# A change to a kernel

A Trainium2 kernel in raw Bass. Each change is traced through the code before it is run; then its result is given, and at the end why.

## The inputs

From the reference program:

~~~python
kernel_name = 'mk_macaron_d1_jaxref_r8_3c3bdf'
~~~

The reference program's inputs, by name, type and shape:

~~~text
L0_attn_x: float32 [1, 1024, 256]
L0_attn_Wq: float32 [256, 256]
L0_attn_bq: float32 [256]
L0_attn_Wk: float32 [256, 64]
L0_attn_bk: float32 [64]
L0_attn_Wv: float32 [256, 64]
L0_attn_bv: float32 [64]
L0_attn_Wo: float32 [256, 256]
L0_attn_bo: float32 [256]
L0_ffn_gate_w: float32 [16, 256]
L0_ffn_sgate_w: float32 [1, 256]
L0_ffn_w13: float32 [16, 352, 256]
L0_ffn_w2: float32 [16, 256, 176]
L0_ffn_shared_gate_up_w: float32 [1408, 256]
L0_ffn_shared_down_w: float32 [256, 704]
~~~

## The kernel

This version passes the check below. Parts that the changes do not touch are left out, as marked.

~~~python
import concourse.bass as bass
from concourse import mybir
from contextlib import ExitStack
F32, F16, BF16, I32 = mybir.dt.float32, mybir.dt.float16, mybir.dt.bfloat16, mybir.dt.int32
ALU, ACT, AX = mybir.AluOpType, mybir.ActivationFunctionType, mybir.AxisListType
P = 128
T, D = 1024, 256
TT = T // P
KC = D // P
NE, FE, FS = 16, 176, 704
TOPK = 4
FEXP = NE * FE
MX = FEXP // P
MT = -(-(FEXP + FS) // P)
FR = FEXP + FS - (MT - 1) * P
assert 2 * FR == P
NS = MT - MX
NX = T * 4 // P + NE - 1
FB = FE - P
WGU = 2 * KC * FE
WE_N = 2 * WGU + 4 * D
# ... lines 22 to 27 stand in the diff
NC = 2
CH = T // NC
TPC = TT // NC
NH, NKV, HD = 32, 8, 8
GQ = NH // NKV
QW, KW = NH * HD, NKV * HD
QKV = QW + 2 * KW
ROW = 32
GLO = P // ROW
GHI = NKV // GLO
EPS = 1e-5
WS = 64.0
NEG = -1.0e30
SCALE = HD ** -0.5
RING = 3
ORDER = (2, 3, 7, 6, 5, 4, 1, 0)
# ... lines 44 to 67 left out
    n, last = 0, None
# ... lines 69 to 82 left out
        kind, t = e[0], e[1]
# ... lines 84 to 114 left out
    free, done, ring, events, at = [0.0] * 4, {}, [0.0] * RING, [], [0] * 4
    def start(e):
        ops, after = work(e)
# ... lines 118 to 134 left out
        for engine, cost in work(e)[0]:
# ... lines 136 to 148 left out
    jobs = [("S", s) for s in range(NS)]
# ... lines 150 to 160 left out
def build(nc, x_in, w_in, gate_in, qkvo_in, bias_in, rope_in, ident_in, mask_in, out):
    ctx = ExitStack()
    with ctx:
        def sb(name, shape, dt):
            return ctx.enter_context(nc.sbuf_tensor(name, shape, dt))
        def sem(name):
# ... lines 167 to 174 stand in the diff
        W_ex = sb("W_ex", [P, NE, WE_N], F16)
        gate_f = sb("gate_f", [P, KC, NG], F32)
        gate_h = sb("gate_h", [P, 2, KC, NG], F16)
        qkvo_h = sb("qkvo_h", [P, 2, KC, QKV + D], F16)
        bias = sb("bias", [P, QKV + D], F32)
        rope = sb("rope", [P, 2, TT, HD], F32)
        ident = sb("ident", [P, P], F32)
# ... lines 182 to 192 stand in the diff
        xgT = R2[:, 0:512].bitcast(F16).rearrange("p (s n) -> p s n", s=2)
        hTe = R2[:, 512:896].bitcast(F16).rearrange("p (s n) -> p s n", s=2)
        h_hl = R2[:, 896:1280].bitcast(F16).rearrange("p (s a n) -> p s a n", s=2, a=2)
        sg_e = R2[:, 1280:1632].rearrange("p (s n) -> p s n", s=2)
        h_e = R2[:, 1632:1984].rearrange("p (s n) -> p s n", s=2)
# ... lines 198 to 213 stand in the diff
        vals = sb("vals", [P, TT, NKV, 32], F32)
        qkv = sb("qkv", [P, 2, QKV], F32)
        rot_a = sb("rot_a", [P, 2, QW + KW], F32)
        maskf = rot_a[:, 0, 0:2 * P].rearrange("p (a n) -> p a n", a=2)
        rot_b = sb("rot_b", [P, 2, QW + KW], F32)
# ... lines 219 to 231 stand in the diff
        tab_e = o_tok[0:1, 32:80].bitcast(I32)
        tab_r = o_tok[0:1, 80:128].bitcast(I32)
# ... lines 234 to 243 left out
        den = sb("den", [P, TT, 2], F32)
        rden = sb("rden", [P, TT, 2], F32)
# ... lines 246 to 259 stand in the diff
        s_w = [sem(f"s_w{i}") for i in range(NST)]
        s_dve = sem("s_dve")
        s_pool = sem("s_pool")
        s_iota = sem("s_iota")
        s_whi = sem("s_whi")
        s_wlo = sem("s_wlo")
# ... lines 266 to 277 left out
        s_sel = sem("s_sel")
        s_rank = sem("s_rank")
# ... lines 280 to 286 stand in the diff
        s_sg = [sem(f"s_sg{c}") for c in range(NC)]
        s_v = [sem(f"s_v{c}") for c in range(NC)]
# ... lines 289 to 291 left out
        s_shared = sem("s_shared")
        s_xg = [sem(f"s_xg{i}") for i in range(8)]
# ... lines 294 to 298 left out
        s_hhie = sem("s_hhie")
        s_hloe = sem("s_hloe")
# ... lines 301 to 309 stand in the diff
        s_ready = sem("s_ready")
        s_xb = sem("s_xb")
# ... lines 312 to 326 left out
        NK = TT * TOPK
        jobs = staging_jobs()
# ... lines 329 to 333 left out
        x_bank, gu_bank, h_bank, y_bank = bank[2:4], bank[0:2], bank[4:6], bank[6:8]
        def filled(eng, e):
            eng.wait_ge(s_fill[turn[e] % RING], turn[e] // RING + 1)
            return ring_bank[turn[e] % RING]
        def taken(eng, e):
# ... lines 339 to 344 stand in the diff
            kind, i = jobs[j]
            src = stage[:, j % NST, :]
# ... lines 347 to 350 left out
            if kind == "P":
                out = []
                for half in range(2):
                    tile = src[:, half * 2 * D:(half + 1) * 2 * D].rearrange("p (u k n) -> p k u n", u=2, k=KC)
                    for e, f, c, n in expert_spans(i + half):
                        to = W_ex[:, e, part * WGU:(part + 1) * WGU].rearrange("p (k u f) -> p k u f", k=KC, u=2)
                        out += [(to[:, k, :, f:f + n], tile[:, k, :, c:c + n]) for k in range(KC)]
                return out
            rows, off = (P, OFF_A) if kind == "A" else (64 + FB, OFF_B)
            return [(W_ex[0:rows, NG_E * i:NG_E * (i + 1), off + part * D:off + (part + 1) * D],
                     src[0:rows].rearrange("p (e n) -> p e n", e=NG_E))]
        def jobs_of_position(s, c):
            counts = (1, 1, 2, 2, 2, 2, 2, 2, 3, 3, 3, 3)
            first = 1 + sum(counts[:2 * s + c])
# ... lines 365 to 393 stand in the diff
                    sp.wait_ge(s_pad, 16 * NE * (f + 1))
# ... lines 395 to 419 stand in the diff
                if t == TPC - 1:
# ... lines 421 to 443 stand in the diff
                nc.gpsimd.iota(e_row[:], pattern=[[CAP, NE]], base=1, channel_multiplier=0,
                               allow_small_or_imprecise_dtypes=True)
                nc.gpsimd.iota(step128[:], pattern=[[P, TT]], base=0, channel_multiplier=0,
# ... lines 447 to 464 stand in the diff
                    nc.gpsimd.tensor_tensor(x_hl[:, t, 1, :], xn[:, t, :], x_hl[:, t, 0, :],
                                            ALU.subtract).then_inc(s_xl[0], 1)
            def scatter(f):
                pool.wait_ge(s_slot, f + 1)
                pool.wait_ge(s_xl[0], (2 * f + 1) * TPC)
                pool.wait_ge(s_xl[1], (2 * f + 1) * TPC)
                for t in range(TT):
# ... lines 472 to 495 stand in the diff
                taken(pool, ("pj", t))
                if t >= 2:
# ... lines 498 to 500 left out
                nc.gpsimd.tensor_tensor(ra.rearrange("p (h d) -> p h d", d=HD),
                                        qkv[:, t % 2, 0:QW + KW].rearrange("p (h d) -> p h d", d=HD),
                                        cos, ALU.mult).then_inc(s_pool, 1)
                pool.wait_ge(s_pool, 3 + t)
                pool.wait_ge(s_swap, t + 1)
                nc.gpsimd.tensor_tensor(ra, ra, rot_b[:, t % 2], ALU.add).then_inc(s_rot, 1)
            pool.wait_ge(s_xn, 2 * TT)
            for t in range(TT):
# ... lines 509 to 516 stand in the diff
                act.wait_ge(s_w[j % NST], 16 * loads_up_to(j))
                parts = job_parts(j, 0)
# ... lines 519 to 524 stand in the diff
                    half = slice(h * TPC, h * TPC + tiles)
                    nc.scalar.activation(sd[:, half], mv[:, half, 1], ACT.Sqrt).then_inc(s_sd, 1)
                def high_part(t):
                    act.wait_ge(s_xn, r * TT + t + 1)
                    nc.scalar.activation(x_hl[:, t, 0, :], xn[:, t, :], ACT.Copy).then_inc(s_xh, 1)
                def evacuate(t):
                    act.wait_ge(s_xps, r * TT + t + 1)
                    ps = bank[t % 4][:, 0:256].bitcast(F16).rearrange("p (a k n) -> p a k n", a=2, k=KC)
                    nc.scalar.activation(xT[:, :, :, t * P:(t + 1) * P], ps, ACT.Copy).then_inc(s_xT, 1)
# ... lines 534 to 560 left out
            def tokens_out(n):
# ... lines 562 to 564 left out
                nc.scalar.activation(xgT[:, n % 2, :], x_bank[n % 2][:, 0:256].bitcast(F16),
                                     ACT.Copy).then_inc(s_xgT, 1)
            def silu_expert(n):
# ... lines 568 to 570 left out
                nc.scalar.activation(sg_e[:, n % 2, :], gu_bank[n % 2][:, 0:FE], ACT.Silu,
                                     scale=1.0 / WS).then_inc(s_sge, 1)
            def high_expert(n):
                act.wait_ge(s_he, n + 1)
# ... lines 575 to 585 stand in the diff
                for s in range(NS):
                    for c in range(NC):
# ... lines 588 to 592 left out
                for s in range(-1, NX + 2):
                    n = f * NX + s
                    if s + 1 < NX:
# ... lines 596 to 603 stand in the diff
            ffn(0)
            layer_norm(1)
            for e in events:
                kind, t = e[0], e[1]
                if kind == "sp":
                    act.wait_ge(s_rot, t + 1)
                    if t == 0:
                        act.wait_ge(s_ready, 2)
# ... lines 612 to 615 left out
                    nc.scalar.activation(kaug[:, t].rearrange("p h (a d) -> p h a d", d=HD)[:, :, 0:2, :],
                                         k.to_broadcast([P, NKV, 2, HD]), ACT.Copy).then_inc(s_qkhi, 1)
                elif kind == "kx":
                    ps = filled(act, e)[:, 0:P].bitcast(F16).rearrange("p (a n) -> p a n", a=GHI)
                    for g in range(GLO):
                        rows = slice(ROW * g, ROW * (g + 1))
# ... lines 622 to 629 stand in the diff
                elif kind == "q2":
                    ps = filled(act, e)[:, 0:GQ * P // 2].bitcast(F16)
                    nc.scalar.activation(qT2[:, t % 4].rearrange("p a n -> p (a n)"), ps,
                                         ACT.Copy).then_inc(free_of(e), 1)
# ... lines 634 to 658 left out
        def _(dve):
            chain = [0]
            def link(ins):
                chain[0] += 1
                ins.then_inc(s_dve, 1)
                dve.wait_ge(s_dve, chain[0])
            def layer_norm(r):
                def statistics(h):
                    tiles = range(h * TPC, (h + 1) * TPC) if r < 2 else ORDER[-2:]
                    for t in tiles:
# ... lines 669 to 675 stand in the diff
                    link(ins)
                    for t in tiles:
# ... lines 678 to 680 left out
                    nc.vector.tensor_scalar(var, var, EPS, None, ALU.add).then_inc(s_var, 1)
                def normalise(t):
                    if t == 0 or (t == TPC and r < 2):
                        h = t // TPC
                        dve.wait_ge(s_sd, 2 * r + h + 1)
                        half = slice(t, t + TPC if r < 2 else TT)
# ... lines 687 to 689 left out
                def low_part(t):
                    dve.wait_ge(s_xh, r * TT + t + 1)
                    nc.vector.tensor_tensor(x_hl[:, t, 1, :], xn[:, t, :], x_hl[:, t, 0, :],
                                            ALU.subtract).then_inc(s_xl[1], 1)
                statistics(0)
                if r == 0:
                    dve.wait_ge(s_const, N_CONST)
                    nc.vector.tensor_copy(ident16[:], ident[:]).then_inc(s_ident, 1)
# ... lines 698 to 704 stand in the diff
                    normalise(t)
                    if t > TPC:
                        low_part(t - 1)
                low_part(TT - 1)
            def router(f):
# ... lines 710 to 726 left out
                link(nc.vector.memset(top[:, :, TOPK:8], -1.0))
                for t in range(TT):
# ... lines 729 to 735 stand in the diff
                link(nc.vector.scalar_tensor_tensor(out=keys, in0=rest[:, :, 0:NE], scalar=0.0, in1=keys,
                                                    op0=ALU.is_lt, op1=ALU.mult))
            def slots(f):
                dve.wait_ge(s_rank, f + 1)
                ins = nc.vector.tensor_copy(rank, bank[7][:, 0:(TT + 1) * NE])
                ins.then_inc(s_rank_read, 1)
                dve.wait_ge(s_rank_read, f + 1)
                if f == 0:
                    dve.wait_ge(s_iota, 1)
                chosen(key, e_row[:])
                for t in range(TT):
                    ins = nc.vector.max(key8[:, t, :], key[:, t, :])
                link(ins)
                nc.vector.tensor_scalar(slot[:], key8[:, :, 0:TOPK], -1.0, None, ALU.add).then_inc(s_slot, 1)
            def tables(f):
                count = rank[:, TT * NE:(TT + 1) * NE]
                link(nc.vector.tensor_tensor(over, count.unsqueeze(2).to_broadcast([P, NE, TT]),
                                             step128[:].unsqueeze(1).to_broadcast([P, NE, TT]), ALU.is_gt))
# ... lines 754 to 792 stand in the diff
                    ins = nc.vector.scalar_tensor_tensor(out=to, in0=src, scalar=WS, in1=hi, op0=ALU.mult,
                                                         op1=ALU.subtract)
                ins.then_inc(s_wlo, 1)
            def gated(f, s, c):
                n, rows = f * NS + s, FR if s == NS - 1 else P
# ... lines 798 to 803 left out
            def low(f, s, c):
                n, rows = f * NS + s, FR if s == NS - 1 else P
# ... lines 806 to 814 left out
            def gated_expert(n):
# ... lines 816 to 818 left out
                nc.vector.scalar_tensor_tensor(out=h_e[:, n % 2, :], in0=gu_bank[n % 2][:, FE:2 * FE], scalar=1.0 / WS,
                                               in1=sg_e[:, n % 2, :], op0=ALU.mult, op1=ALU.mult).then_inc(s_he, 1)
            def hidden_out(n):
                dve.wait_ge(s_hp, n + 1)
                if n >= 2:
                    dve.wait_ge(s_ye, n - 1)
                nc.vector.tensor_copy(hTe[:, n % 2, :], h_bank[n % 2][:, 0:192].bitcast(F16)).then_inc(s_hTe, 1)
            def low_expert(n):
# ... lines 827 to 880 stand in the diff
            nc.vector.scalar_tensor_tensor(out=gate_h[:, 1], in0=gate_f[:], scalar=WS, in1=gate_h[:, 0],
# ... lines 882 to 888 stand in the diff
                if kind == "va":
# ... lines 890 to 895 left out
                elif kind == "pj":
                    ps = filled(dve, e)
# ... lines 898 to 955 left out
                elif kind == "f2a":
                    dve.wait_ge(s_ohi, t + 1)
                    nc.vector.tensor_tensor(o_hl[:, 1], o_tok[:], o_hl[:, 0], ALU.subtract).then_inc(s_olo, 1)
                elif kind == "f3":
                    ps = filled(dve, e)
                    t = ORDER[t]
                    dve.wait_ge(s_xb, t + 1)
                    nc.vector.scalar_tensor_tensor(out=x_res[:, t, :], in0=ps[:, 0:D], scalar=1.0 / WS,
                                                   in1=x_res[:, t, :], op0=ALU.mult,
# ... lines 965 to 971 stand in the diff
                n = 0
# ... lines 973 to 978 left out
            def layer_norm(r, tiles=range(TT)):
                for t in tiles:
# ... lines 981 to 983 left out
                    ps = bank[t % 4][:, 0:256].bitcast(F16)
# ... lines 985 to 1002 left out
            def down(f, s, c):
                rows = FR if s == NS - 1 else P
# ... lines 1005 to 1011 left out
            def tokens(n):
                pe.wait_ge(s_xg[n % 8], 16 * (n // 8 + 1))
                if n >= 2:
# ... lines 1015 to 1021 stand in the diff
                if f == 0 and s < NE and s % NG_E == 0:
                    pe.wait_ge(s_wlo, group_jobs[s // NG_E])
# ... lines 1024 to 1032 left out
            def hidden(n):
# ... lines 1034 to 1036 left out
                ps = h_bank[n % 2][:, 0:192].bitcast(F16)
# ... lines 1038 to 1042 left out
                ins.then_inc(s_hp, 1)
            def expert_down(f, s, e):
# ... lines 1045 to 1051 stand in the diff
                o, h = y_bank[n % 2][:, 0:D], hTe[:, n % 2, :]
                nc.tensor.matmul(o, h[:, 0:P], rows(0, OFF_A), start=True, stop=False)
# ... lines 1054 to 1056 left out
                nc.tensor.matmul(o, h[0:FB, 2 * P:3 * P], rows(1, OFF_B, FB), start=False,
                                 stop=True).then_inc(s_ye, 1)
# ... lines 1059 to 1249 left out
    after = np.triu(np.full((P, P), NEG, f32), 1)
# ... lines 1251 to 1259 left out
~~~

## The check

Each version is built for the chip and then run in the instruction-level simulator with its race detector on. The run must end, and the outputs must be finite and agree with the reference within bounds. A version can fail by a data race, a semaphore race, a deadlock, NaN or inf, wrong values, a read of memory that it has not written, or a refusal by the build. The simulator fills memory that was never written with NaN and refuses most reads of bytes that still belong to an earlier tile.

## Change 1, to the kernel above

~~~diff
--- before.py
+++ after.py
@@ -22,6 +22,7 @@
 OFF_A, OFF_B = 2 * WGU, 2 * WGU + 2 * D
 NST = 4
 CAP = T + P
+XR = D + NE + 2
 NG_E = 4
 WC = 3 * D
 NG = NE + 1
@@ -167,8 +168,9 @@
             return ctx.enter_context(nc.semaphore(name))
         psum = ctx.enter_context(nc.psum_tensor("psum", [P, 8 * 512], F32))
         bank = [psum[:, 512 * i:512 * (i + 1)] for i in range(8)]
-        xg_dram = nc.dram_tensor("xg_dram", (NE * CAP, 2 * D), F16).ap()
-        y_dram = [nc.dram_tensor(f"y_dram{f}", (NX * P, D), F32).ap() for f in range(2)]
+        xg_dram = nc.dram_tensor("xg_dram", (NE * CAP + P, XR), F32).ap()
+        pad_dram = nc.dram_tensor("pad_dram", (P, XR), F32).ap()
+        acc_dram = [[nc.dram_tensor(f"acc_dram{f}{a}", (T + P, D), F32).ap() for a in range(2)] for f in range(2)]
         x_res = sb("x_res", [P, TT, D], F32)
         xT = sb("xT", [P, 2, KC, T], F16)
         W_sh = sb("W_sh", [P, 2, NS, WC], F16)
@@ -182,11 +184,15 @@
         ident16 = sb("ident16", [P, P], F16)
         identb = sb("identb", [P, P], BF16)
         maskb = sb("maskb", [P, 2, P], BF16)
-        R1 = sb("R1", [P, 4096], F32)
+        R1 = sb("R1", [P, 2048 + TT * XR], F32)
         R2 = sb("R2", [P, 4096], F32)
         xn = R1[:, 0:2048].rearrange("p (t d) -> p t d", t=TT)
-        x_hl = R1[:, 2048:4096].bitcast(F16).rearrange("p (t a d) -> p t a d", t=TT, a=2)
-        xg = R1[:, 2048:4096].bitcast(F16).rearrange("p (s n) -> p s n", s=8)
+        row_f = R1[:, 2048:2048 + TT * XR].rearrange("p (t n) -> p t n", t=TT)
+        row_i = R1[:, 2048:2048 + TT * XR].bitcast(I32).rearrange("p (t n) -> p t n", t=TT)
+        row_h = R1[:, 2048:2048 + TT * XR].bitcast(F16).rearrange("p (t n) -> p t n", t=TT)
+        x_hl = row_h[:, :, 0:2 * D].rearrange("p t (a d) -> p t a d", a=2)
+        cf = row_f[:, :, D:D + NE]
+        token = row_i[:, :, D + NE:XR]
         v = R1[:, 0:2048].rearrange("p (s c n) -> p s c n", s=2, c=NC)
         hT = R2[:, 0:2048].bitcast(F16).rearrange("p (a s n) -> p a s n", a=2, s=2)
         sg = R2[:, 2048:3072].rearrange("p (c n) -> p c n", c=NC)
@@ -198,16 +204,15 @@
         y_sb = R2[:, 2048:3072].rearrange("p (s n) -> p s n", s=4)
         rank = R2[:, 3072:3216]
         key = R2[:, 3216:3344].rearrange("p (t e) -> p t e", t=TT)
-        ykey = R2[:, 3344:3472].rearrange("p (t e) -> p t e", t=TT)
         key8 = R2[:, 3472:3536].rearrange("p (t k) -> p t k", t=TT)
-        ykey8 = R2[:, 3536:3600].rearrange("p (t k) -> p t k", t=TT)
         sel = R2[:, 3600:3672].bitcast(F16).rearrange("p (t e) -> p t e", t=TT + 1)
         over = R2[:, 3672:3800].rearrange("p (e j) -> p e j", j=TT)
         tiles_e = R2[:, 3800:3816]
         ends = R2[:, 3816:3832]
         starts = R2[:, 3832:3848]
         qaug = R2[:, :].bitcast(F16).rearrange("p (t h r) -> p t h r", t=TT, r=ROW)
-        prob = R1[:, :].rearrange("p (s g n) -> p s g n", s=2, g=GLO)
+        acc = R2[:, :].rearrange("p (a t d) -> p a t d", a=2, t=TT)
+        prob = R1[:, 0:4096].rearrange("p (s g n) -> p s g n", s=2, g=GLO)
         kT = sb("kT", [P, NKV, T], F16)
         stage = kT[:, :, :].rearrange("p g n -> p (g n)").bitcast(F32).rearrange("p (s n) -> p s n", s=NST)
         kaug = sb("kaug", [P, TT, NKV, ROW], F16)
@@ -219,13 +224,15 @@
         qTs = sb("qTs", [P, 2 * GHI * GQ * P + 4 * GQ * P], F16)
         qT1 = qTs[:, 0:2048].rearrange("p (s a n) -> p s a n", s=2, a=GHI * GQ)
         qT2 = qTs[:, 2048:4096].rearrange("p (s j n) -> p s j n", s=4, j=GQ)
-        y_got = qTs[:, :].bitcast(F32).rearrange("p (s n) -> p s n", s=8)
+        past = qTs[:, 0:2 * (NX + 1) * NE].bitcast(F32).rearrange("p (i e) -> p i e", e=NE)
+        begun = qTs[:, 2 * (NX + 1) * NE:4 * (NX + 1) * NE].bitcast(F32).rearrange("p (i e) -> p i e", e=NE)
+        pad_f = qkv[:, :, :].rearrange("p a n -> p (a n)")[:, 0:XR]
+        zeros = rot_b[:, 0, 0:D]
         m_part = sb("m_part", [P, NH, 2], F32)
         m_row = sb("m_row", [P, UH], F32)
         oT = sb("oT", [P, 2, 512], F32)
-        same = oT[:, 0, :].rearrange("p (t k e) -> p t k e", t=TT, k=TOPK)
-        past = oT[0:1, :, :].rearrange("p a n -> p (a n)")[:, 0:(NX + 1) * NE].rearrange("p (i e) -> p i e", e=NE)
-        tab_f = oT[0:1, 1, 256:512].rearrange("p (a n) -> p a n", a=4)
+        whose = oT[:, :, :].rearrange("p a n -> p (a n)")[:, 0:(NX + 1) * NE].rearrange("p (i e) -> p i e", e=NE)
+        tab_f = oT[0:1, 1, 256:496].rearrange("p (a n) -> p a n", a=5)
         o_rs = sb("o_rs", [P, 2, GQ, GLO], F32)
         o_tok = sb("o_tok", [P, D], F32)
         slot = o_tok[:, 0:32].bitcast(I32).rearrange("p (t k) -> p t k", t=TT)
@@ -246,14 +253,13 @@
         pr = sb("pr", [P, TT, NE + TOPK], F32)
         top = sb("top", [P, TT, 8], F32)
         rest = sb("rest", [P, TT, NE + TOPK], F32)
-        cf = sb("cf", [P, TT, NE], F32)
-        y_row = sb("y_row", [P, TT, TOPK], I32)
-        ck = sb("ck", [P, TT, TOPK], F32)
+        coef = sb("coef", [P, 4], F32)
+        coef_of = sb("coef_of", [P, NE], F32)
         ones = sb("ones", [P, P], F16)
         below = sb("below", [P, P], F16)
         e_row = sb("e_row", [P, NE], F32)
         step128 = sb("step128", [P, TT], F32)
-        index = sb("index", [1, NX + 1], F32)
+        index = sb("index", [P, NX + 1], F32)
         s_x = [sem(f"s_x{t}") for t in range(TT)]
         s_const = sem("s_const")
         s_late = sem("s_late")
@@ -280,7 +286,10 @@
         s_rank_read = sem("s_rank_read")
         s_slot = sem("s_slot")
         s_tab = sem("s_tab")
-        s_y_row = sem("s_y_row")
+        s_pad_src = sem("s_pad_src")
+        s_pad_rows = sem("s_pad_rows")
+        s_zero = sem("s_zero")
+        s_coef = sem("s_coef")
         s_scat = sem("s_scat")
         s_pad = sem("s_pad")
         s_gu = [sem(f"s_gu{c}") for c in range(NC)]
@@ -301,9 +310,9 @@
         s_hp = sem("s_hp")
         s_hTe = sem("s_hTe")
         s_ye = sem("s_ye")
-        s_ysb = [sem(f"s_ysb{i}") for i in range(2)]
-        s_yst = [sem(f"s_yst{i}") for i in range(4)]
-        s_got = [sem(f"s_got{i}") for i in range(8)]
+        s_ysb = sem("s_ysb")
+        s_add = [sem(f"s_add{i}") for i in range(2)]
+        s_acc = [sem(f"s_acc{h}") for h in range(2)]
         s_comb = sem("s_comb")
         s_ident = sem("s_ident")
         s_out = sem("s_out")
@@ -339,6 +348,8 @@
             eng.wait_ge(s_free[turn[e] % RING], turn[e] // RING + 1)
         def free_of(e):
             return s_free[turn[e] % RING]
+        def adds_up_to(n):
+            return 16 * (n // 2 + 1)
         def loads_up_to(j):
             return sum(2 if jobs[i][0] == "B" else 1 for i in range(j % NST, j + 1, NST))
         def job_parts(j, part):
@@ -365,29 +376,27 @@
             return range(first, first + counts[2 * s + c])
         group_jobs = [max(j for j, job in enumerate(jobs) if job == ("B", g)) + 1 for g in range(NE // NG_E)]
         block = ctx.enter_context(nc.Block())
+        w_rows = w_in.rearrange("m p n -> (m p) n")[:, 2 * D:3 * D]
+        def load_job(eng, j):
+            kind, i = jobs[j]
+            to, done = stage[:, j % NST, :], s_w[j % NST]
+            if kind == "S":
+                eng.dma_start(to[:, 0:WC], w_in[MX + i]).then_inc(done, 16)
+            elif kind == "Q":
+                eng.dma_start(to[:, 0:QKV + D], qkvo_in[:, i, :]).then_inc(done, 16)
+            elif kind == "P":
+                eng.dma_start(to.rearrange("p (m n) -> p m n", m=2),
+                              w_in[i:i + 2, :, 0:2 * D].rearrange("m p n -> p m n")).then_inc(done, 16)
+            else:
+                rows = w_rows[NG_E * i * FE:NG_E * (i + 1) * FE, :].rearrange("(e f) n -> f e n", e=NG_E)
+                to = to.rearrange("p (e n) -> p e n", e=NG_E)
+                if kind == "A":
+                    eng.dma_start(to, rows[0:P]).then_inc(done, 16)
+                else:
+                    eng.dma_start(to[0:FB], rows[P:FE]).then_inc(done, 16)
+                    eng.dma_start(to[64:64 + FB], rows[P:FE]).then_inc(done, 16)
         @block.sync
         def _(sp):
-            w_rows = w_in.rearrange("m p n -> (m p) n")[:, 2 * D:3 * D]
-            def load_job(j):
-                if j >= NST:
-                    sp.wait_ge(s_wlo, j - NST + 1)
-                kind, i = jobs[j]
-                to, done = stage[:, j % NST, :], s_w[j % NST]
-                if kind == "S":
-                    sp.dma_start(to[:, 0:WC], w_in[MX + i]).then_inc(done, 16)
-                elif kind == "Q":
-                    sp.dma_start(to[:, 0:QKV + D], qkvo_in[:, i, :]).then_inc(done, 16)
-                elif kind == "P":
-                    sp.dma_start(to.rearrange("p (m n) -> p m n", m=2),
-                                 w_in[i:i + 2, :, 0:2 * D].rearrange("m p n -> p m n")).then_inc(done, 16)
-                else:
-                    rows = w_rows[NG_E * i * FE:NG_E * (i + 1) * FE, :].rearrange("(e f) n -> f e n", e=NG_E)
-                    to = to.rearrange("p (e n) -> p e n", e=NG_E)
-                    if kind == "A":
-                        sp.dma_start(to, rows[0:P]).then_inc(done, 16)
-                    else:
-                        sp.dma_start(to[0:FB], rows[P:FE]).then_inc(done, 16)
-                        sp.dma_start(to[64:64 + FB], rows[P:FE]).then_inc(done, 16)
             def load_tokens(f, s):
                 n = f * NX + s
                 if s == 0:
@@ -395,25 +404,22 @@
                     sp.wait_ge(s_scat, 16 * NK * (f + 1))
                 if n >= 8:
                     sp.wait_ge(s_xgp, n - 7)
-                r = sp.value_load(tab_r[0:1, s:s + 1], min_val=0, max_val=NE * CAP - P)
-                sp.dma_start(xg[:, n % 8, :], xg_dram[bass.ds(r, P), :]).then_inc(s_xg[n % 8], 16)
+                    sp.wait_ge(s_add[n % 2], adds_up_to(n - 8))
+                r = sp.value_load(tab_r[0:1, s:s + 1], min_val=0, max_val=NE * CAP)
+                sp.dma_start(row_f[:, n % 8, :], xg_dram[bass.ds(r, P), :]).then_inc(s_xg[n % 8], 16)
             def fill_pads(f):
                 sp.wait_ge(s_tab, f + 1)
+                sp.wait_ge(s_pad_rows, 32)
                 for e in range(NE):
                     r = sp.value_load(tab_p[0:1, e:e + 1], min_val=0, max_val=NE * CAP - P)
-                    sp.dma_start(xg_dram[bass.ds(r, P), :],
-                                 x_hl[:, 0].rearrange("p a d -> p (a d)")).then_inc(s_pad, 16)
-            def store_result(f, s):
-                n = f * NX + s
-                sp.wait_ge(s_ysb[n % 2], n // 2 + 1)
-                sp.dma_start(y_dram[f][s * P:(s + 1) * P, :], y_sb[:, n % 4, :]).then_inc(s_yst[n % 4], 16)
-            def experts(f):
-                for s in range(4):
-                    load_tokens(f, s)
-                for s in range(NX):
-                    if s + 4 < NX:
-                        load_tokens(f, s + 4)
-                    store_result(f, s)
+                    sp.dma_start(xg_dram[bass.ds(r, P), :], pad_dram).then_inc(s_pad, 16)
+            def load_sums(f):
+                for n in (f * NX + NX - 2, f * NX + NX - 1):
+                    sp.wait_ge(s_add[n % 2], adds_up_to(n))
+                for h in range(2):
+                    for a in range(2):
+                        rows = acc_dram[f][a][h * CH:(h + 1) * CH, :].rearrange("(t p) d -> p t d", p=P)
+                        sp.dma_start(acc[:, a, h * TPC:(h + 1) * TPC, :], rows).then_inc(s_acc[h], 16)
             xv = x_in.rearrange("(t p) d -> t p d", p=P)
             for t in range(TT):
                 sp.dma_start(x_res[:, t, :], xv[t]).then_inc(s_x[t], 16)
@@ -421,23 +427,32 @@
                     sp.dma_start(ident[:], ident_in).then_inc(s_const, 16)
                     sp.dma_start(gate_f[:], gate_in).then_inc(s_const, 16)
                 if t >= TT - 2:
-                    load_job(t - TT + 2)
+                    load_job(sp, t - TT + 2)
             for j in range(2, NST):
-                load_job(j)
+                load_job(sp, j)
             sp.dma_start(maskf, mask_in).then_inc(s_late, 16)
             sp.dma_start(bias[:], bias_in).then_inc(s_late, 16)
             sp.dma_start(rope[:], rope_in).then_inc(s_late, 16)
-            for j in range(NST, len(jobs)):
-                load_job(j)
+            sp.wait_ge(s_pad_src, 2)
+            sp.dma_start(pad_dram, pad_f).then_inc(s_pad_rows, 16)
+            sp.dma_start(xg_dram[NE * CAP:NE * CAP + P, :], pad_f).then_inc(s_pad_rows, 16)
             fill_pads(0)
-            experts(0)
-            fill_pads(1)
-            experts(1)
+            for f in range(2):
+                for a in range(2):
+                    sp.dma_start(acc_dram[f][a].rearrange("(t p) d -> p t d", p=P),
+                                 zeros.unsqueeze(1).to_broadcast([P, TT + 1, D])).then_inc(s_zero, 16)
             ov = out.rearrange("(t p) d -> p t d", p=P)
-            for t in range(TT):
-                sp.wait_ge(s_comb, NK + TOPK * (t + 1))
-                sp.dma_start(ov[:, t, :], x_res[:, t, :]).then_inc(s_out, 16)
-            sp.wait_ge(s_out, 16 * TT)
+            for f in range(2):
+                if f:
+                    fill_pads(f)
+                for s in range(NX):
+                    load_tokens(f, s)
+                load_sums(f)
+            for h in range(2):
+                half = slice(h * TPC, (h + 1) * TPC)
+                sp.wait_ge(s_comb, 2 + h + 1)
+                sp.dma_start(ov[:, half, :], x_res[:, half, :]).then_inc(s_out, 16)
+            sp.wait_ge(s_out, 32)
         @block.gpsimd
         def _(pool):
             def constants():
@@ -447,18 +462,30 @@
                                allow_small_or_imprecise_dtypes=True)
                 nc.gpsimd.iota(index[:], pattern=[[1, NX + 1]], base=0, channel_multiplier=0,
                                allow_small_or_imprecise_dtypes=True)
-                nc.gpsimd.memset(ones[:], 1.0).then_inc(s_pool, 1)
+                nc.gpsimd.memset(ones[:], 1.0)
+                nc.gpsimd.memset(zeros, 0.0)
+                nc.gpsimd.memset(pad_f, 0.0).then_inc(s_pool, 1)
                 pool.wait_ge(s_pool, 1)
+                nc.gpsimd.iota(pad_f[:, D + NE:XR].bitcast(I32), pattern=[[0, XR - D - NE]], base=T,
+                               channel_multiplier=1).then_inc(s_pad_src, 2)
                 nc.gpsimd.affine_select(out=below[:], in_=ones[:], pattern=[[1, P]], compare_op=ALU.is_gt, fill=0.0,
                                         base=0, channel_multiplier=-1).then_inc(s_iota, 1)
-            def attention_tiles():
-                pool.wait_ge(s_wlo, len(jobs))
-                nc.gpsimd.memset(kT[:, :, :].rearrange("p g n -> p (g n)").bitcast(F32), 0.0)
-                nc.gpsimd.memset(kaug[:], 0.0)
-                nc.gpsimd.memset(vals[:], 0.0).then_inc(s_pool, 1)
-                pool.wait_ge(s_pool, 2)
-                nc.gpsimd.memset(kaug[:, :, :, 24:26], 1.0)
-                nc.gpsimd.memset(vals[:, :, :, HD:HD + 1], 1.0).then_inc(s_ready, 1)
+            def attention_tiles(s):
+                if s == 14:
+                    pool.wait_ge(s_wlo, len(jobs))
+                    nc.gpsimd.memset(kT[:, 0:NKV // 2, :].rearrange("p g n -> p (g n)").bitcast(F32), 0.0)
+                elif s == 18:
+                    nc.gpsimd.memset(kT[:, NKV // 2:NKV, :].rearrange("p g n -> p (g n)").bitcast(F32), 0.0)
+                elif s == 22:
+                    nc.gpsimd.memset(kaug[:], 0.0)
+                    nc.gpsimd.memset(vals[:], 0.0).then_inc(s_pool, 1)
+                elif s == 26:
+                    pool.wait_ge(s_pool, 2)
+                    nc.gpsimd.memset(kaug[:, :, :, 24:26], 1.0)
+                    nc.gpsimd.memset(vals[:, :, :, HD:HD + 1], 1.0).then_inc(s_ready, 1)
+            def token_numbers():
+                nc.gpsimd.iota(token, pattern=[[P, TT], [0, XR - D - NE]], base=0,
+                               channel_multiplier=1)
             def low_parts(r):
                 for t in range(TPC):
                     pool.wait_ge(s_xh, r * TT + t + 1)
@@ -472,24 +499,25 @@
                     for k in range(TOPK):
                         nc.gpsimd.indirect_dma_start(
                             xg_dram, bass.IndirectOffsetOnAxis(ap=slot[:, t, k:k + 1], axis=0),
-                            x_hl[:, t].rearrange("p a d -> p (a d)"), None).then_inc(s_scat, 16)
-            def gather(f):
-                pool.wait_ge(s_y_row, f + 1)
-                for i in range(4):
-                    last = max(n for n in range((f + 1) * NX) if n % 4 == i)
-                    pool.wait_ge(s_yst[i], 16 * (last // 4 + 1))
-                for j in range(NK):
-                    if j >= 8:
-                        pool.wait_ge(s_comb, f * NK + j - 7)
-                    nc.gpsimd.indirect_dma_start(
-                        y_got[:, j % 8, :], None, y_dram[f],
-                        bass.IndirectOffsetOnAxis(ap=y_row[:, j // TOPK, j % TOPK:j % TOPK + 1], axis=0)
-                    ).then_inc(s_got[j % 8], 16)
+                            row_f[:, t, :], None).then_inc(s_scat, 16)
+            def add_up(f, s):
+                n = f * NX + s
+                pool.wait_ge(s_ysb, n + 1)
+                if s == 0 and f == 0:
+                    pool.wait_ge(s_zero, 64)
+                if n >= 2:
+                    pool.wait_ge(s_add[n % 2], adds_up_to(n - 2))
+                nc.gpsimd.indirect_dma_start(
+                    acc_dram[f][n % 2], bass.IndirectOffsetOnAxis(ap=row_i[:, n % 8, D + NE:D + NE + 1], axis=0),
+                    y_sb[:, n % 4, :], None, compute_op=ALU.add).then_inc(s_add[n % 2], 16)
             constants()
+            token_numbers()
             low_parts(0)
             scatter(0)
-            attention_tiles()
-            gather(0)
+            for s in range(NX):
+                add_up(0, s)
+                attention_tiles(s)
+            pool.wait_ge(s_comb, 2)
             nc.gpsimd.memset(qaug[:, :, :, 24:32], 0.0).then_inc(s_ready, 1)
             low_parts(1)
             for t in range(TT):
@@ -509,8 +537,10 @@
                 nc.gpsimd.tensor_tensor(x_res[:, t, :], x_res[:, t, :], bias[:, QKV:QKV + D],
                                         ALU.add).then_inc(s_xb, 1)
             low_parts(2)
+            token_numbers()
             scatter(1)
-            gather(1)
+            for s in range(NX):
+                add_up(1, s)
         @block.scalar
         def _(act):
             def weights_high(j):
@@ -519,6 +549,9 @@
                 for to, src in parts:
                     ins = nc.scalar.activation(to, src, ACT.Copy, scale=WS)
                 ins.then_inc(s_whi, 1)
+                if j >= 1 and j + NST - 1 < len(jobs):
+                    act.wait_ge(s_wlo, j)
+                    load_job(act, j + NST - 1)
             def layer_norm(r):
                 def deviation(h, tiles=TPC):
                     act.wait_ge(s_var, 2 * r + h + 1)
@@ -575,11 +608,6 @@
                 if n >= 2:
                     act.wait_ge(s_hp, n - 1)
                 nc.scalar.activation(h_hl[:, n % 2, 0, 0:FE], h_e[:, n % 2, :], ACT.Copy).then_inc(s_hhie, 1)
-            def result_out(n):
-                act.wait_ge(s_ye, n + 1)
-                if n >= 4:
-                    act.wait_ge(s_yst[n % 4], 16 * (n // 4))
-                nc.scalar.activation(y_sb[:, n % 4, :], y_bank[n % 2][:, 0:D], ACT.Copy).then_inc(s_ysb[n % 2], 1)
             def ffn(f):
                 act.wait_ge(s_d, f + 1)
                 nc.scalar.activation(ex[:], lg[:], ACT.Exp).then_inc(s_ex, 1)
@@ -596,8 +624,6 @@
                         tokens_out(n + 1)
                     if 0 <= s < NX:
                         silu_expert(n)
-                    if s >= 2 and n % 2:
-                        result_out(n - 2)
                     if 0 <= s < NX:
                         high_expert(n)
             layer_norm(0)
@@ -622,8 +648,6 @@
                         ins = nc.scalar.activation(kT[rows, g:NKV:GLO, t * P:(t + 1) * P], ps[rows], ACT.Copy)
                     ins.then_inc(free_of(e), 1)
                 elif kind == "q1":
-                    if t == 0:
-                        act.wait_ge(s_comb, TT * TOPK)
                     ps = filled(act, e)
                     nc.scalar.activation(qT1[:, t % 2].rearrange("p a n -> p (a n)"), ps.bitcast(F16),
                                          ACT.Copy).then_inc(free_of(e), 1)
@@ -669,7 +693,7 @@
                         if r == 0:
                             dve.wait_ge(s_x[t], 16)
                         elif r == 1:
-                            dve.wait_ge(s_comb, TOPK * (t + 1))
+                            dve.wait_ge(s_comb, h + 1)
                         else:
                             taken(dve, ("f3", ORDER.index(t)))
                         ins = nc.vector.bn_stats(st[:, t, :], x_res[:, t, :])
@@ -698,7 +722,7 @@
                 for t in range(TPC):
                     normalise(t)
                 if r == 1:
-                    combine(0, range(TPC, TT))
+                    combine(0, 1)
                 if r < 2:
                     statistics(1)
                 for t in range(TPC, TT):
@@ -729,7 +753,12 @@
                     ins = nc.vector.match_replace(out=rest[:, t, :], in_to_replace=top[:, t, :],
                                                   in_values=pr[:, t, :], imm_value=-1.0)
                 link(ins)
-                nc.vector.tensor_scalar(sel[:, 0:TT, :], rest[:, :, 0:NE], 0.0, None, ALU.is_lt).then_inc(s_sel, 1)
+                ins = nc.vector.tensor_scalar(sel[:, 0:TT, :], rest[:, :, 0:NE], 0.0, None, ALU.is_lt)
+                ins.then_inc(s_sel, 1)
+                dve.wait_ge(s_sel, f + 1)
+                nc.vector.scalar_tensor_tensor(out=cf, in0=sel[:, 0:TT, :], scalar=0.5 / WS, in1=pr[:, :, 0:NE],
+                                               op0=ALU.mult, op1=ALU.mult)
+                link(nc.vector.tensor_scalar(rden[:, :, 1], rden[:, :, 1], 0.5 / WS, None, ALU.mult))
             def chosen(keys, offset):
                 at = rank[:, 0:TT * NE].rearrange("p (t e) -> p t e", t=TT)
                 link(nc.vector.tensor_tensor(keys, at, offset.unsqueeze(1).to_broadcast([P, TT, NE]), ALU.add))
@@ -754,39 +783,27 @@
                 link(nc.vector.tensor_reduce(tiles_e, over, axis=AX.X, op=ALU.add))
                 link(nc.vector.tensor_scalar(tiles_e, tiles_e, 1.0, None, ALU.max))
                 link(nc.vector.tensor_tensor_scan(ends, ones[:, 0:NE], tiles_e, 0.0, ALU.mult, ALU.add))
-                link(nc.vector.tensor_tensor(past, index[:].unsqueeze(2).to_broadcast([1, NX + 1, NE]),
-                                             ends[0:1].unsqueeze(1).to_broadcast([1, NX + 1, NE]), ALU.is_ge))
                 nx = NX + 1
-                link(nc.vector.tensor_reduce(tab_f[:, 0, 0:nx], past, axis=AX.X, op=ALU.add))
-                link(nc.vector.tensor_tensor(past, past, tiles_e[0:1].unsqueeze(1).to_broadcast([1, nx, NE]),
+                numbers = index[:].unsqueeze(2).to_broadcast([P, nx, NE])
+                nc.vector.tensor_tensor(past, numbers, ends.unsqueeze(1).to_broadcast([P, nx, NE]), ALU.is_ge)
+                link(nc.vector.tensor_tensor(starts, ends, tiles_e, ALU.subtract))
+                link(nc.vector.tensor_tensor(begun, numbers, starts.unsqueeze(1).to_broadcast([P, nx, NE]), ALU.is_ge))
+                nc.vector.tensor_tensor(whose, begun, past, ALU.subtract)
+                link(nc.vector.tensor_reduce(tab_f[:, 0, 0:nx], past[0:1], axis=AX.X, op=ALU.add))
+                link(nc.vector.tensor_tensor(past[0:1], past[0:1], tiles_e[0:1].unsqueeze(1).to_broadcast([1, nx, NE]),
                                              ALU.mult))
-                nc.vector.tensor_reduce(tab_f[:, 1, 0:nx], past, axis=AX.X, op=ALU.add)
+                nc.vector.tensor_reduce(tab_f[:, 1, 0:nx], past[0:1], axis=AX.X, op=ALU.add)
+                nc.vector.tensor_copy(tab_f[:, 4, 0:nx], tab_f[:, 0, 0:nx])
                 link(nc.vector.tensor_scalar(tab_f[:, 0, 0:nx], tab_f[:, 0, 0:nx], NE - 1.0, None, ALU.min))
                 nc.vector.tensor_copy(tab_e, tab_f[:, 0, 0:nx])
-                link(nc.vector.tensor_tensor(tab_f[:, 1, 0:nx], index[:], tab_f[:, 1, 0:nx], ALU.subtract))
-                link(nc.vector.tensor_scalar(tab_f[:, 2, 0:nx], index[:], ends[0:1, NE - 1:NE], float(P),
+                link(nc.vector.tensor_tensor(tab_f[:, 1, 0:nx], index[0:1], tab_f[:, 1, 0:nx], ALU.subtract))
+                link(nc.vector.tensor_scalar(tab_f[:, 2, 0:nx], index[0:1], ends[0:1, NE - 1:NE], float(P),
                                              ALU.is_lt, ALU.mult))
                 link(nc.vector.tensor_tensor(tab_f[:, 1, 0:nx], tab_f[:, 1, 0:nx], tab_f[:, 2, 0:nx], ALU.mult))
                 link(nc.vector.tensor_scalar(tab_f[:, 3, 0:NE], e_row[0:1], -1.0, None, ALU.add))
                 nc.vector.tensor_tensor(tab_p, tab_f[:, 3, 0:NE], count[0:1], ALU.add)
-                nc.vector.scalar_tensor_tensor(out=tab_r, in0=tab_f[:, 0, 0:nx], scalar=float(CAP),
+                nc.vector.scalar_tensor_tensor(out=tab_r, in0=tab_f[:, 4, 0:nx], scalar=float(CAP),
                                                in1=tab_f[:, 1, 0:nx], op0=ALU.mult, op1=ALU.add).then_inc(s_tab, 1)
-                link(nc.vector.tensor_tensor(starts, ends, tiles_e, ALU.subtract))
-                link(nc.vector.tensor_scalar(starts, starts, float(P), 1.0, ALU.mult, ALU.add))
-                chosen(ykey, starts)
-                for t in range(TT):
-                    ins = nc.vector.max(ykey8[:, t, :], ykey[:, t, :])
-                link(ins)
-                nc.vector.tensor_scalar(y_row[:], ykey8[:, :, 0:TOPK], -1.0, None, ALU.add).then_inc(s_y_row, 1)
-                dve.wait_ge(s_tab, f + 1)
-                nc.vector.tensor_scalar(cf[:], pr[:, :, 0:NE], 0.5 / WS, None, ALU.mult)
-                link(nc.vector.tensor_tensor(same, key.unsqueeze(2).to_broadcast([P, TT, TOPK, NE]),
-                                             key8[:, :, 0:TOPK].unsqueeze(3).to_broadcast([P, TT, TOPK, NE]),
-                                             ALU.is_equal))
-                link(nc.vector.tensor_tensor(same, same, cf[:].unsqueeze(2).to_broadcast([P, TT, TOPK, NE]),
-                                             ALU.mult))
-                nc.vector.tensor_reduce(ck[:], same, axis=AX.X, op=ALU.add)
-                link(nc.vector.tensor_scalar(rden[:, :, 1], rden[:, :, 1], 0.5 / WS, None, ALU.mult))
             def weights_low(j):
                 dve.wait_ge(s_whi, j + 1)
                 for (to, src), (hi, _) in zip(job_parts(j, 1), job_parts(j, 0)):
@@ -827,54 +844,58 @@
                 dve.wait_ge(s_hhie, n + 1)
                 nc.vector.tensor_tensor(h_hl[:, n % 2, 1, 0:FE], h_e[:, n % 2, :], h_hl[:, n % 2, 0, 0:FE],
                                         ALU.subtract).then_inc(s_hloe, 1)
+            def coefficient(f, s):
+                n = f * NX + s
+                dve.wait_ge(s_xg[n % 8], 16 * (n // 8 + 1))
+                nc.vector.scalar_tensor_tensor(out=coef_of[:], in0=row_f[:, n % 8, D:D + NE], scalar=1.0,
+                                               in1=whose[:, s, :], op0=ALU.mult, op1=ALU.mult,
+                                               accum_out=coef[:, n % 4:n % 4 + 1]).then_inc(s_coef, 1)
             def result_out(n):
                 dve.wait_ge(s_ye, n + 1)
+                dve.wait_ge(s_coef, n + 1)
                 if n >= 4:
-                    dve.wait_ge(s_yst[n % 4], 16 * (n // 4))
-                nc.vector.tensor_copy(y_sb[:, n % 4, :], y_bank[n % 2][:, 0:D]).then_inc(s_ysb[n % 2], 1)
-            def combine(f, tiles):
-                for t in tiles:
-                    for k in range(TOPK):
-                        j = t * TOPK + k
-                        uses = sum(1 for i in range(f * NK + j + 1) if i % 8 == j % 8)
-                        dve.wait_ge(s_got[j % 8], 16 * uses)
-                        if k:
-                            dve.wait_ge(s_comb, f * NK + j)
-                        else:
-                            dve.wait_ge(s_shared, f * TT + t + 1)
-                        nc.vector.scalar_tensor_tensor(out=x_res[:, t, :], in0=y_got[:, j % 8, :],
-                                                       scalar=ck[:, t, k:k + 1], in1=x_res[:, t, :], op0=ALU.mult,
-                                                       op1=ALU.add).then_inc(s_comb, 1)
+                    dve.wait_ge(s_add[n % 2], adds_up_to(n - 4))
+                nc.vector.tensor_scalar(y_sb[:, n % 4, :], y_bank[n % 2][:, 0:D], coef[:, n % 4:n % 4 + 1], None,
+                                        ALU.mult).then_inc(s_ysb, 1)
+            def combine(f, h):
+                half = slice(h * TPC, (h + 1) * TPC)
+                dve.wait_ge(s_acc[h], 32 * (f + 1))
+                link(nc.vector.tensor_tensor(x_res[:, half, :], x_res[:, half, :], acc[:, 0, half, :], ALU.add))
+                nc.vector.tensor_tensor(x_res[:, half, :], x_res[:, half, :], acc[:, 1, half, :],
+                                        ALU.add).then_inc(s_comb, 1)
             def ffn(f):
                 router(f)
                 for s in range(NS):
                     for c in range(NC):
                         gated(f, s, c)
+                        if (s, c) == (0, 0):
+                            slots(f)
                         if f == 0:
                             for j in jobs_of_position(s, c):
                                 weights_low(j)
                         low(f, s, c)
                     if s == 0:
-                        slots(f)
+                        tables(f)
                     if s == 1:
-                        tables(f)
                         if f == 0:
                             dve.wait_ge(s_late, N_LATE)
                             nc.vector.tensor_copy(identb[:], ident[:])
                             nc.vector.tensor_copy(maskb[:], maskf)
                 for t in range(TT):
                     shared_out(f, t)
+                dve.wait_ge(s_shared, (f + 1) * TT)
                 link(nc.vector.memset(h_hl[:, :, :, FE:192], 0.0))
                 for s in range(NX + 2):
                     n = f * NX + s
                     if s < NX:
+                        coefficient(f, s)
                         gated_expert(n)
                     if 1 <= s < NX + 1:
                         hidden_out(n - 1)
-                    if s >= 2 and n % 2 == 0:
-                        result_out(n - 2)
                     if s < NX:
                         low_expert(n)
+                    if s >= 2:
+                        result_out(n - 2)
             nc.vector.memset(pr[:, :, NE:NE + TOPK], -1.0)
             layer_norm(0)
             dve.wait_ge(s_ghi, 1)
@@ -882,7 +903,7 @@
                                            op0=ALU.mult, op1=ALU.subtract).then_inc(s_glo, 1)
             weights_low(0)
             ffn(0)
-            combine(0, range(TPC))
+            combine(0, 0)
             layer_norm(1)
             for e in events:
                 kind, t = e[0], e[1]
@@ -965,7 +986,8 @@
                                                    op1=ALU.add).then_inc(free_of(e), 1)
             layer_norm(2)
             ffn(1)
-            combine(1, range(TT))
+            combine(1, 0)
+            combine(1, 1)
         @block.tensor
         def _(pe):
             def split_product(o, stat, mov, k_parts, first=True, last=True, **kw):
@@ -1015,7 +1037,7 @@
                     pe.wait_ge(s_xgT, n - 1)
                 ps = x_bank[n % 2][:, 0:256].bitcast(F16)
                 for q in range(2 * KC):
-                    ins = nc.tensor.transpose(ps[:, q * P:(q + 1) * P], xg[:, n % 8, q * P:(q + 1) * P], ident16[:])
+                    ins = nc.tensor.transpose(ps[:, q * P:(q + 1) * P], row_h[:, n % 8, q * P:(q + 1) * P], ident16[:])
                 ins.then_inc(s_xgp, 1)
             def expert_gate_up(f, s, e):
                 n = f * NX + s
@@ -1045,7 +1067,7 @@
                 n = f * NX + s
                 pe.wait_ge(s_hTe, n + 1)
                 if n >= 2:
-                    pe.wait_ge(s_ysb[n % 2], n // 2)
+                    pe.wait_ge(s_ysb, n - 1)
                 def rows(part, off, parts=P):
                     at = off + part * D
                     return W_ex[0:parts, bass.ds(e, 1), at:at + D].rearrange("p o n -> p (o n)")
~~~

### Trace

**Step 1, the hunks in order.**
- Constants: XR = 256+16+2 = 274.
- DRAM: `xg_dram` becomes F32 rows of 274 plus P spare rows; `pad_dram` and four `acc_dram` of 1152 rows are new.
- R1 grows to 2048+8·274 = 4240 words; `row_f/row_i/row_h`, `cf` and `token` are views of it. `acc` covers R2.
- `past` moves to qTs, where `begun` is new; `whose` and `tab_f` (5 rows) sit in oT; `pad_f` is in qkv, `zeros` in rot_b.
- `coef` and `coef_of` are new; `index` gets P partitions.
- Semaphores: s_pad_src, s_pad_rows, s_zero, s_coef, s_add, s_acc are added, s_ysb becomes one, and s_yst/s_got/s_y_row go.
- `load_job` goes partly to ScalarE. SP gets pads, zeroing, loads and sums. Pool gets `token_numbers`, `add_up` and a split `attention_tiles`.
- VectorE gets `coefficient`, a scaled `result_out`, a new `combine`, and earlier `slots`/`tables`.
- PE reads `row_h` and waits on the single s_ysb.

**Step 2, shapes.** NX = 32+15 = 47, so nx = 48 and 48·16 = 768 words. `past` is F16 columns 0:1536 and `begun` 1536:3072 of 4096. `whose` is oT words 0:768; `tab_f` is words 768:1008, and 240 = 5·48. `acc` is 2·8·256 = 4096. R1 grows 576 bytes, while the removed cf, y_row and ck free 768 bytes and coef and coef_of take 80. Space shrinks by 112 bytes.

**Step 3, tables.** `past` is unlinked, but the linked `starts` follows it on the FIFO engine before `whose` reads. `whose` is followed by the linked reduce before `past[0:1]` is overwritten. For an unused tile, tab_f row 4 is 16 and row 1 is 0, giving NE·CAP. The slice ends at NE·CAP+P, exactly the tensor's end. `begun - past` is one-hot for a used tile and zero for an unused one.

**Step 4, pads.** Pad row p names token T+p, so a partial tile has distinct targets in T..T+127, inside 1152 rows. `pad_f` is fully zeroed, then its last two words are overwritten after `pool.wait_ge(s_pool, 1)`. The increment of 2 on s_pad_src meets the wait for 2. Both pad-row DMAs are awaited by `s_pad_rows, 32`. The zeroing source spans TT+1 = 9 tiles, 1152 rows. Pool waits for s_zero at 64 before its first add.

**Step 5, expert ring.** For n=0, `load_tokens` fills slot 0, `coefficient` waits for s_xg[0] ≥ 16, and `result_out(0)` waits for s_ye 1 and s_coef 1. `add_up` waits for s_ysb 1. For n=8, SP waits for s_xgp 1 and s_add[0] ≥ 16, so the old token column has been read.
For n=47 (f=1, s=0), parity 1: `adds_up_to(45)` = 16·23, and the odd numbers 1..45 are 23. The count survives the odd NX. The last, n=93, waits for adds_up_to(91) = 736, or 46 adds. Accumulates into one table are serial, as the Trainium skill's DMA page requires, and the two parities have separate tables.
y_sb slot n%4 waits for add n-4; PE waits for s_ysb ≥ n-1, covering bank user n-2. These close.

**Step 6, sums.** SP waits for the last add of each parity, then fills `acc`. Each s_acc[h] receives two DMAs per f: 32, then 64. s_comb runs 1, 2, 3, 4; statistics ask for h+1, output for 3 and 4. Pool's qaug memset waits for s_comb 2, after both halves are read. Combine's first add is linked before the second reads x_res.

**Step 7, weight staging.** `weights_high(j)` waits for s_wlo ≥ j, then loads job j+3 into slot (j-1)%4. The slot is free. Could ScalarE and VectorE lock? VectorE runs `weights_low` after `gated(s,c)`; the place of `weights_high` relative to the silu on ScalarE is in lines 588-592, left out. The place of PE's rank product, on which the earlier `slots` depends, is also left out. Neither can be settled.

**Step 8, coefficients.** `cf` waits for s_sel, since it reads `sel`; the linked rden line behind it completes it. s_slot comes later, so Pool sees it. `coef_of` is rewritten each trip, but `low_expert(n)` waits for s_hhie, which follows `gated_expert(n)`, queued behind `coefficient(n)`. Ordered.

**Step 9, token column.** `nc.gpsimd.iota(token, ...)` carries no increment. Who orders it before the scatter's source read of `row_f[:, t, :]`, words 272:274 included?
First call: `constants(); token_numbers(); low_parts(0); scatter(0)`. The four subtractions queued behind the iota increment s_xl[0], and scatter waits for s_xl[0] ≥ 4, which partly comes from Pool instructions after the iota. That covers it.
Second call: `low_parts(2)`, `token_numbers()`, `scatter(1)`. Scatter waits for s_slot ≥ 2, s_xl[0] ≥ 12 and s_xl[1] ≥ 12. The 12th s_xl[0] increment comes from `low_parts(2)`, ahead of the iota. s_xl[1] and s_slot come from VectorE, whose chain depends on low parts, never on the iota. No Pool instruction with an increment lies between the iota and the first indirect DMA.

**Step 10, does Pool program order close it?** The Trainium skill's GPSIMD page says consecutive Pool instructions are not a barrier between Q7 cores, and completion gates only what waits on the semaphore. The descriptors are made by two Q7 cores, and the DMA reads all 128 partitions through separate ports. Nothing on that page orders an iota share of another core with that read. The kernel itself waits on its own s_pool and s_xl before dependent Pool work. The old bytes at that column can be attention `prob` data or a previous tile's token numbers, so the write matters. In practice s_slot arrives long after the iota, so values may be right while the order is missing.

**Step 11, weighing.** The firmest finding is the unordered pair in the second FFN: iota write of `token` against the scatter's DMA read. It is present on every schedule. Behind it stands a possible lock through the unseen placement of staging and rank work. The remaining doubt is whether the detector takes Pool issue order as order for a DMA on its queue. The forecast is a data race.

Verdict before the run: it fails with a data race (chance of passing: 39 in 100).

### Result

The version failed with a data race.

~~~text
RaceCondition: Single-core race (core 0)
READ(R1) without proper synchronization with prior op WRITE(R1) which is Pool instruction #137, but this READ is only synchronized with Pool instructions through #136. The current op is SDMA packets on SWDGE queue 0 (qPoolDynamic) engines 0,1,2,3,4,5,6,7,8,9,10,11,12,13,14,15 (#79 on engine 0).
Prior Instruction I-2471 :  PL Iota out=[dt.int32@R1_set+2320:[[4240, 128], [274, 8], [1, 2]]] pattern=[[128, 8], [0, 2]] base=0 channel_multiplier=1 
Current Instruction I-2477 :  PL DMACopy out=[dt.float32@xg_dram_set:[[274, 18560], [1, 274]]] in=[dt.float32@R1_set+2048:[[4240, 128], [1, 274]], dt.int32@o_tok_set:[[256, 128], [1, 1]], R[Pool_last_index_2475]] queue=qPoolDynamic mode=Copy oob_is_err=True cce_op=AluOpType.bypass single_packet=False ant_dge_precooked=False  update:S[s_scat]+=16
~~~

## Trying a fix

Steps 9 and 10 found this fault. Pool instruction #137, I-2471, is the second `token_numbers()` iota; I-2477 is a `scatter(1)` DMA reading `row_f[:, t, :]`, synchronized only through #136. The iota needs its own increment, awaited in `scatter` on both calls.

~~~diff
--- before.py
+++ after.py
@@ -291,4 +291,5 @@
         s_zero = sem("s_zero")
         s_coef = sem("s_coef")
+        s_token = sem("s_token")
         s_scat = sem("s_scat")
         s_pad = sem("s_pad")
@@ -486,5 +487,5 @@
             def token_numbers():
                 nc.gpsimd.iota(token, pattern=[[P, TT], [0, XR - D - NE]], base=0,
-                               channel_multiplier=1)
+                               channel_multiplier=1).then_inc(s_token, 1)
             def low_parts(r):
                 for t in range(TPC):
@@ -493,4 +494,5 @@
                                             ALU.subtract).then_inc(s_xl[0], 1)
             def scatter(f):
+                pool.wait_ge(s_token, f + 1)
                 pool.wait_ge(s_slot, f + 1)
                 pool.wait_ge(s_xl[0], (2 * f + 1) * TPC)
~~~

`token_numbers()` runs once before each scatter, so `s_token` reaches 1 and 2, matching `f + 1`. All scatter DMAs then follow the completed iota, without shifting the `s_pool` counts. The iota precedes the wait on Pool and depends on nothing behind it, so no lock is added. One semaphore is added where the change dropped more. The remaining risk is a second-FFN fault after the first scatter; the first FFN already exercised the same expert ring, which makes that less likely. Chance of passing: 85 in 100.

The patched version passed the check.

The run confirms that the awaited iota clears the race and that nothing behind it fails; the patched version was not run on a chip. The patch cures the fault. It keeps the whole change and adds no order in the first FFN, where `s_xl[0]` at 4 already covered the iota. Placing `token_numbers()` ahead of `low_parts(2)` would let the existing `s_xl[0]` wait cover the scatter's read, but it is no cure as it stands. No Pool wait printed in front of that place covers the attention's use of `prob`, which shares most of the token words of R1, and the waits for `s_xh` inside `low_parts(2)` would then come too late.

## Why change 1 failed

The Trainium skill's GPSIMD page says that completion gates only what waits on the instruction's semaphore, and that Pool order is no barrier between cores. Before the change the scatter sent only `x_hl`, whose Pool and VectorE writes raise the awaited `s_xl`. Stale token words in `xg_dram` would reach `add_up`, which uses them as row offsets. Whether a chip would send them is not run.

The trace in hindsight. Step 9 decided it: it found the iota after the last awaited `s_xl[0]` increment and named the second call. Step 10 rightly refused Pool program order as a closure.

Step 9 needs one correction. It says of `s_xl[0]` ≥ 4 that it "partly comes from Pool instructions after the iota"; all four increments are the subtractions of `low_parts(0)`, since VectorE increments `s_xl[1]`.

The first result settles the doubt whether the checker takes Pool issue order as order for a queued DMA: it does not. The lock left open in step 7 rested on left-out lines; the patched version keeps that placement and ran to its end.

To carry over. When a Pool compute instruction without an increment is added ahead of a DMA issued from Pool that reads its output, check that some semaphore count the DMA waits for, directly or through another engine, needs an increment by that instruction or by a later Pool compute instruction, or that an explicit drain stands between the two. The same helper can be covered at one call site and exposed at another, so check each call's order.
